# A change to a kernel

A Trainium2 kernel in Tile for eight cores. Each change is traced through the code before it is run; then its result is given, and at the end why.

## The inputs

From the reference program:

~~~python
kernel_name = 'mk_hybrid_d1_jaxref_r4_710573'
~~~

The reference program's inputs, by name, type and shape, before any split over the cores:

~~~text
L0_attn_a_x: bfloat16 [16, 512, 256]
L0_attn_a_in_proj_w: bfloat16 [256, 1024]
L0_attn_a_in_proj_b: bfloat16 [1024]
L0_attn_a_conv_w: bfloat16 [512, 1, 4]
L0_attn_a_conv_b: bfloat16 [512]
L0_attn_a_x_proj_w: bfloat16 [512, 544]
L0_attn_a_x_proj_b: bfloat16 [544]
L0_attn_a_dt_proj_w: bfloat16 [16, 512]
L0_attn_a_dt_proj_b: bfloat16 [512]
L0_attn_a_D: bfloat16 [512]
L0_attn_a_out_proj_w: bfloat16 [512, 256]
L0_attn_a_out_proj_b: bfloat16 [256]
L0_attn_b_w_q: bfloat16 [256, 256]
L0_attn_b_w_k: bfloat16 [256, 256]
L0_attn_b_w_v: bfloat16 [256, 256]
L0_ffn_Wr: bfloat16 [256, 8]
L0_ffn_W1: bfloat16 [8, 256, 1024]
L0_ffn_b1: bfloat16 [8, 1024]
L0_ffn_W2: bfloat16 [8, 1024, 256]
L0_ffn_b2: bfloat16 [8, 256]
~~~

## The kernel

This version passes the check below. Lines that stand in the diff are not repeated here, as marked.

~~~python
import concourse.bass as bass
from concourse import mybir
BF = mybir.dt.bfloat16
F32 = mybir.dt.float32
ALU = mybir.AluOpType
AF = mybir.ActivationFunctionType
AX = mybir.AxisListType
DM, DI, NS, T, NB = 256, 512, 16, 512, 2
E, H, CAP = 8, 1024, 80
EPS = 1e-5
BIG = 30000.0
def input_shard_spec():
    return {"L0_attn_a_x": (("core_a", "core_b", "hbm"), None, None)}
class K:
    turn = 0
    tags, sfx = ["mA", "mB"], "A"
    def __init__(self, tc, ins, out):
        self.tc, self.nc, self.ins, self.out = tc, tc.nc, {k: v[:] for k, v in ins.items()}, out[:]
    def mm(self, out, lhsT, rhs, start=True, stop=True):
        self.nc.tensor.matmul(out, lhsT, rhs, start=start, stop=stop, skip_group_check=True)
    def act(self, out, in_, func, **kw):
        self.nc.scalar.activation(out, in_, func, **kw)
    def ptag(self):
        self.turn += 1
        return self.tags[self.turn % len(self.tags)]
    def ps(self):
        return self.psum.tile([128, 512], F32, name="mm", tag=self.ptag())
    def psb(self):
# ... lines 29 to 39 stand in the diff
        A = "L0_attn_a_"
        ld = nc.sync.dma_start
        self.x_in = []
        for b in range(NB):
            self.x_in.append(self.big.tile([128, 2, 2, DM], BF, name=f"xin{b}"))
        def load_x(b, eng):
            src = ins[A + "x"][b].rearrange("(h p r) c -> p r h c", h=2, p=128, r=2)
# ... lines 47 to 60 stand in the diff
        nc.scalar.dma_start(out=rows[12:16, :], in_=ins[A + "x_proj_b"][32:544].rearrange("(r p) -> r p", p=128))
        nc.scalar.dma_start(out=rows[16:20, :], in_=ins[A + "dt_proj_b"].rearrange("(r p) -> r p", p=128))
        nc.scalar.dma_start(out=rows[20:24, :], in_=ins[A + "D"].rearrange("(r p) -> r p", p=128))
        nc.scalar.dma_start(out=rows[24:25, :], in_=ins[A + "x_proj_b"][0:128].rearrange("(r p) -> r p", p=128))
        load_x(1, nc.sync)
        self.w_xp = c.tile([128, 4, 544], BF, name="w_xp")
        ld(out=self.w_xp[:], in_=ins[A + "x_proj_w"].rearrange("(k p) n -> p k n", p=128))
        self.w_dt = c.tile([128, DI], BF, name="w_dt")
        nc.gpsimd.memset(self.w_dt[:], 0.0)
        ld(out=self.w_dt[0:16, :], in_=ins[A + "dt_proj_w"])
        self.bbp = c.tile([128, NS], BF, name="bbp")
        nc.gpsimd.memset(self.bbp[:], 0.0)
        ld(out=self.bbp[0:1, :], in_=ins[A + "x_proj_b"][16:32].rearrange("(o n) -> o n", o=1))
        self.nhalf = c.tile([128, 4], F32, name="nhalf")
        nc.gpsimd.memset(self.nhalf[:], -0.5)
        self.row0 = self.masked("row0", ALU.not_equal, 0, 0.0, 1.0, [[0, 128]])
        p = self.psb()
# ... lines 78 to 86 stand in the diff
                nc.gpsimd.tensor_scalar(self.cdiag[:, d, k, :], self.ident[:], cwf[:, d, k : k + 1], 0.0, ALU.mult, ALU.add)
    def setup2(self):
        nc, ins = self.nc, self.ins
        c = self.const
        A = "L0_attn_a_"
        ld = nc.sync.dma_start
        for d in range(4):
            nc.gpsimd.tensor_scalar(self.ddiag[:, d, :], self.ident[:], self.vec[:, 20 + d : 21 + d], 0.0, ALU.mult, ALU.add)
        self.w_out = c.tile([128, 4, DM], BF, name="w_out")
        ld(out=self.w_out[:], in_=ins[A + "out_proj_w"].rearrange("(k p) n -> p k n", p=128))
        self.opb = c.tile([128, DM], BF, name="opb")
        nc.gpsimd.memset(self.opb[:], 0.0)
# ... lines 99 to 111 stand in the diff
        self.w1 = self.big.tile([128, E, 2, H], BF, name="w1")
        for e in range(E):
            ld(out=self.w1[:, e], in_=ins["L0_ffn_W1"][e].rearrange("(k p) n -> p k n", p=128))
        self.lt = self.masked("lt", ALU.is_ge, 0, 0.0, 1.0, [[-1, 128]])
        self.le = self.masked("le", ALU.is_gt, 0, 0.0, 1.0, [[-1, 128]])
        self.ones = c.tile([128, 128], BF, name="ones")
# ... lines 118 to 128 stand in the diff
                for ck in range(2):
                    nc.tensor.transpose(p[:, dk * 256 + ck * 128 : dk * 256 + ck * 128 + 128], src[:, ck, dk * 128 : dk * 128 + 128], self.ident[:])
            nc.vector.tensor_copy(dst[:], p[:, 0:512].rearrange("p (a b) -> p a b", a=2))
        self.wqk = c.tile([128, 2, DM], BF, name="wqk")
        p = self.ps()
        for ck in range(2):
            for dk in range(2):
                self.mm(p[:, ck * 256 : ck * 256 + 256], wqT[:, dk, ck * 128 : ck * 128 + 128], wkT[:, dk, :], start=(ck == 0 and dk == 0), stop=(dk == 1))
        nc.vector.tensor_copy(self.wqk[:], p[:].rearrange("p (a b) -> p a b", a=2))
    def load_w2(self):
        self.w2 = []
        for e in range(E):
# ... lines 141 to 146 stand in the diff
        mv = pool.tile([128, 4, 2], F32, name="mv", tag="mv" + self.sfx)
        for j in range(4):
            nc.vector.bn_stats(st[:, j, :], x[:, j, :])
            nc.vector.bn_aggr(mv[:, j, :], st[:, j, :])
        rs = pool.tile([128, 4], F32, name="rs", tag="rs" + self.sfx)
        nc.vector.tensor_scalar(rs[:], mv[:, :, 1], EPS, None, ALU.add)
        nc.gpsimd.tensor_tensor(rs[:], rs[:], self.nhalf[:], ALU.pow)
        xn = pool.tile([128, 4, DM], BF, name="xn", tag="xn" + self.sfx, bufs=1)
# ... lines 155 to 161 stand in the diff
                nc.tensor.transpose(p[:, cc * 512 + j * 128 : cc * 512 + j * 128 + 128], xn[:, j, cc * 128 : cc * 128 + 128], self.ident[:])
        xnT = pool.tile([128, 2, T], BF, name="xnT", tag="xnT" + self.sfx, bufs=1)
        nc.vector.tensor_copy(xnT[:], p[:].rearrange("p (a b) -> p a b", a=2))
        return xn, xnT
    def buf(self, b, name, shape, off):
        if b == 0:
            return self.w2p.tile(shape, BF, name=name + "0", offset=off)
        tag = "xcs1" if off == 16384 else name + "1"
        return self.mp.tile(shape, BF, name=name + "1", tag=tag)
    def mamba_a(self, b):
        nc = self.nc
        m = self.mp
        S = self.st[b]
        x = self.x_in[b][:].rearrange("p r h c -> p (r h) c")
        xn, xnT = self.ln(x, self.sp)
# ... lines 177 to 187 stand in the diff
            taps = [[(1, 0), (0, 1), (1, 1), (0, 2)], [(0, 1), (1, 1), (0, 2), (1, 2)]]
            for r in range(2):
# ... lines 190 to 200 stand in the diff
        S = self.st[b]
        xcs = S["xcs"]
        xcf = xcs[:].rearrange("p d r k -> p d (r k)")
        p = self.ps()
        for k in range(4):
            self.mm(p[:], self.w_xp[:, k, 0:128], xcf[:, k, :], start=k == 0, stop=k == 3)
        ds = m.tile([128, T], BF, name="ds", tag="ds")
        nc.vector.tensor_scalar(ds[:], p[:], self.vec[:, 24:25], None, ALU.add)
        p = self.ps()
        for j in range(4):
            for k in range(4):
                self.mm(p[:, j * 16 : j * 16 + 16], xcf[:, k, j * 128 : j * 128 + 128], self.w_xp[:, k, 16:32], start=(j == 0 and k == 0), stop=False)
            self.mm(p[:, j * 16 : j * 16 + 16], self.row0[:], self.bbp[:], start=False)
        Bt = m.tile([128, 4, NS], BF, name="Bt", tag="Bt")
        nc.vector.tensor_copy(Bt[:], p[:, 0:64].rearrange("p (a b) -> p a b", a=4))
        Bs = m.tile([128, 2], F32, name="Bs", tag="Bs")
        nc.vector.tensor_reduce(Bs[:], Bt[:, 0:2, :], AX.X, ALU.add)
        dB = self.buf(b, "dB", [128, 4, NS, 128], 0)
        for j in range(4):
            nc.gpsimd.affine_select(out=dB[:, j], in_=Bt[:, j, :].unsqueeze(2).to_broadcast([128, NS, 128]), pattern=[[0, NS], [-1, 128]], compare_op=ALU.is_equal, fill=0.0, base=0, channel_multiplier=1)
# ... lines 221 to 238 stand in the diff
        vT = m.tile([128, 2, 2, DI], BF, name="vT", tag="vT", bufs=2)
        dT = m.tile([128, 2, DI], BF, name="dT", tag="dT", bufs=2)
        for r in range(3):
            p = self.psb()
            for h in range(2):
                for d in range(4):
                    src = v[:, d, r, h * 128 : h * 128 + 128] if r < 2 else dl[:, d, 1, h * 128 : h * 128 + 128]
                    nc.tensor.transpose(p[:, h * 512 + d * 128 : h * 512 + d * 128 + 128], src, self.ident[:])
            dst = vT[:, r] if r < 2 else dT[:]
            nc.vector.tensor_copy(dst, p[:].rearrange("p (a b) -> p a b", a=2))
        S.update(dB=dB, dS=dS, u=u, dl=dl, vT=vT, dT=dT)
    def mamba_c(self, b):
        nc = self.nc
        m = self.mp
        S = self.st[b]
        x, sz, dB, dS, u, dl, vT, dT = (S[k] for k in ("x", "sz", "dB", "dS", "u", "dl", "vT", "dT"))
        yg = self.buf(b, "yg", [128, 4, T], 16384)
        for dp in range(2):
            ys = []
            lam = m.tile([128, 2, 256], F32, name="lam", tag="lam")
            nc.vector.tensor_tensor(lam[:], dl[:, dp * 2 : dp * 2 + 2, 0, 0:256], dl[:, dp * 2 : dp * 2 + 2, 1, 0:256], ALU.add)
            nc.vector.memset(lam[:, :, 0:1], BIG)
            a1 = m.tile([128, 2, 256], BF, name="a1", tag="a1")
            self.act(a1[:], lam[:], AF.Exp, scale=-1.0)
            for dd in range(2):
                d = dp * 2 + dd
                y = self.psum.tile([128, 2, 256], F32, name="y", tag="y")
                self.mm(y[:].rearrange("p a b -> p (a b)"), self.ddiag[:, d, :], u[:, d, :], start=True, stop=False)
                for h in range(2):
# ... lines 268 to 277 stand in the diff
                nc.gpsimd.tensor_tensor(W[:], ee[:], vbc, ALU.mult)
                for i in range(2):
                    n = np_ * 2 + i
                    if i == 0:
                        self.act(ap[:, :, 0, :], lam[:], AF.Exp, scale=-float(n + 1))
                        nc.gpsimd.tensor_tensor(ap[:, :, 1, :], ap[:, :, 0, :], a1[:], ALU.mult)
                    self.act(ae[:, :, i, :], dl[:, dp * 2 : dp * 2 + 2, 0, 1:257], AF.Exp, scale=-float(n + 1))
                for dd in range(2):
                    d = dp * 2 + dd
                    c = self.psum.tile([128, 2, 256], F32, name="c", tag="c")
                    for h in range(2):
                        self.mm(c[:, :, h * 128 : h * 128 + 128], vT[:, 1, h, d * 128 : d * 128 + 128], dB[:, 2 + h, np_ * 2 : np_ * 2 + 2, :], start=h == 0, stop=False)
# ... lines 290 to 309 stand in the diff
                for d in range(4):
# ... lines 311 to 336 stand in the diff
        p = self.ps()
        first = True
        for r in range(2):
            for h in range(2):
                j = r * 2 + h
                terms = []
                for r2 in range(2):
                    if h == 1:
                        terms.append((self.ones, r2 * 2))
                    terms.append((self.le if r2 < r else self.lt, r2 * 2 + h))
                for i, (msk, j2) in enumerate(terms):
# ... lines 348 to 420 stand in the diff
                j = jp * 2 + jj
# ... lines 422 to 427 stand in the diff
                j = r * 2 + h
                nh = h + 1
                p = self.ps()
                pv = p[:].rearrange("p (r h k) -> p r h k", r=2, h=2)
                for cc in range(2):
# ... lines 433 to 456 stand in the diff
        with self.tc.collective(replica_groups=[list(range(8))], shared_outs=[every[:]], sems=1) as cc:
            (recv,) = cc.sems
            inc = cc.remote_dma_broadcast_einops(every[:], fin[:].rearrange("p a b -> p (a b)"), remote_sem=recv, repeat="R p f -> S p R f")
            cc.wait_inc(recv, inc, acquire=[every[:]])
        dst = self.out.rearrange("(R b) (h p r) c -> b r h p R c", b=NB, h=2, p=128, r=2)
        src = every[:].rearrange("p R (r h c) -> r h p R c", r=2, h=2)
# ... lines 463 to 508 stand in the diff
~~~

## The check

Each version is built for the chip and then run in the instruction-level simulator with its race detector on. The run must end, and the outputs must be finite and agree with the reference within bounds. A version can fail by a data race, a semaphore race, a deadlock, NaN or inf, wrong values, a read of memory that it has not written, or a refusal by the build. The simulator fills memory that was never written with NaN and refuses most reads of bytes that still belong to an earlier tile. Tile gives a tile its slot at its first write; tiles of one tag take their slots in the order in which the code first writes them, while other ready work may be reordered; a deadlock over slots is found when the kernel is built.

## Change 1, to the kernel above

~~~diff
--- before.py
+++ after.py
@@ -29,11 +29,16 @@
         return self.psum.tile([128, 1024], BF, name="mmb", tag=self.ptag())
     def masked(self, name, cmp, base, fill_in, fill, pat, shape=None, cm=1, dt=BF, src=None):
         nc = self.nc
-        t = self.const.tile(shape or [128, 128], dt, name=name)
+        t = src
         if src is None:
+            t = self.last = self.const.tile(shape or [128, 128], dt, name=name)
             nc.gpsimd.memset(t[:], fill_in)
         nc.gpsimd.affine_select(out=t[:], in_=t[:], pattern=pat, compare_op=cmp, fill=fill, base=base, channel_multiplier=cm)
         return t
+    def ft(self, name, shape, off, dt=BF):
+        return self.fp.tile(shape, dt, name=name, offset=off)
+    def st_(self, name, shape, dt=F32):
+        return self.sp.tile(shape, dt, name=name, tag=name + self.sfx, bufs=1)
     def setup(self):
         nc, ins = self.nc, self.ins
         c = self.const
@@ -47,14 +52,14 @@
             for r in range(2):
                 eng.dma_start(out=self.x_in[b][:, r, :, :], in_=src[:, r, :, :])
         load_x(0, nc.sync)
-        rows = self.tmp.tile([128, 128], BF, name="rows")
+        rows = self.ft("rows", [128, 128], 12288)
         nc.gpsimd.memset(rows[:], 0.0)
         self.ident = self.masked("ident", ALU.not_equal, 0, 0.0, 1.0, [[-1, 128]])
-        cw = self.tmp.tile([128, 4, 4], BF, name="cw")
+        cw = self.ft("cw", [128, 4, 4], 12544)
         nc.scalar.dma_start(out=rows[0:8, :], in_=ins[A + "in_proj_b"].rearrange("(r p) -> r p", p=128))
         nc.scalar.dma_start(out=cw[:], in_=ins[A + "conv_w"].rearrange("(d p) o k -> p d (o k)", p=128))
         nc.scalar.dma_start(out=rows[8:12, :], in_=ins[A + "conv_b"].rearrange("(r p) -> r p", p=128))
-        self.w_in = self.tmp.tile([128, 2, 2 * DI], BF, name="w_in")
+        self.w_in = self.ft("w_in", [128, 2, 2 * DI], 0)
         win = ins[A + "in_proj_w"].rearrange("(k p) n -> p k n", p=128)
         ld(out=self.w_in[:, :, 0:512], in_=win[:, :, 0:512])
         ld(out=self.w_in[:, :, 512:1024], in_=win[:, :, 512:1024])
@@ -78,9 +83,9 @@
         nc.tensor.transpose(p[:, 0:128], rows[:], self.ident[:])
         self.vec = c.tile([128, 32], F32, name="vec")
         nc.vector.tensor_copy(self.vec[:], p[:, 0:32])
-        cwf = self.tmp.tile([128, 4, 4], F32, name="cwf")
+        cwf = self.ft("cwf", [128, 4, 4], 12576, F32)
         nc.vector.tensor_copy(cwf[:], cw[:])
-        self.cdiag = self.tmp.tile([128, 4, 4, 128], BF, name="cdiag")
+        self.cdiag = self.ft("cdiag", [128, 4, 4, 128], 4096)
         self.ddiag = c.tile([128, 4, 128], BF, name="ddiag")
         for d in range(4):
             for k in range(4):
@@ -99,13 +104,22 @@
         ld(out=self.opb[0:1, :], in_=ins[A + "out_proj_b"].rearrange("(o n) -> o n", o=1))
         self.w_r = c.tile([128, 2, E], BF, name="w_r")
         ld(out=self.w_r[:], in_=ins["L0_ffn_Wr"].rearrange("(k p) n -> p k n", p=128))
-        self.b1p = c.tile([128, E, 128], BF, name="b1p")
-        nc.gpsimd.memset(self.b1p[:], 0.0)
-        ld(out=self.b1p[0:8, :, :], in_=ins["L0_ffn_b1"].rearrange("e (k p) -> k e p", p=128))
-        self.b2p = c.tile([128, DM], BF, name="b2p")
-        nc.gpsimd.memset(self.b2p[:], 0.0)
-        ld(out=self.b2p[0:8, :], in_=ins["L0_ffn_b2"])
-        self.w_q, self.w_k = [self.tmp.tile([128, 2, DM], BF, name=f"w_{n}") for n in "qk"]
+        rows = self.ft("rowsB", [128, 128], 12800)
+        nc.gpsimd.memset(rows[:], 0.0)
+        ld(out=rows[0:64, :], in_=ins["L0_ffn_b1"].rearrange("e (k p) -> (e k) p", p=128))
+        for cc in range(2):
+            ld(out=rows[64 + 8 * cc : 72 + 8 * cc, :], in_=ins["L0_ffn_b2"][:, cc * 128 : cc * 128 + 128])
+        p = self.psb()
+        nc.tensor.transpose(p[:, 0:128], rows[:], self.ident[:])
+        self.b1 = c.tile([128, E, 8], F32, name="b1")
+        nc.vector.tensor_copy(self.b1[:], p[:, 0:64].rearrange("p (a b) -> p a b", a=E))
+        self.b1h = c.tile([128, E, 8], BF, name="b1h")
+        nc.vector.tensor_copy(self.b1h[:], p[:, 0:64].rearrange("p (a b) -> p a b", a=E))
+        self.nb1 = c.tile([128, E, 8], F32, name="nb1")
+        nc.vector.tensor_scalar(self.nb1[:], self.b1[:], -1.0, None, ALU.mult)
+        self.b2 = c.tile([128, 2, E], F32, name="b2")
+        nc.vector.tensor_copy(self.b2[:], p[:, 64:80].rearrange("p (a b) -> p a b", a=2))
+        self.w_q, self.w_k = [self.ft(f"w_{n}", [128, 2, DM], 8192 + 1024 * i) for i, n in enumerate("qk")]
         self.w_v = c.tile([128, 2, DM], BF, name="w_v")
         for n, t in zip("qkv", (self.w_q, self.w_k, self.w_v)):
             ld(out=t[:], in_=ins[f"L0_attn_b_w_{n}"].rearrange("(k p) n -> p k n", p=128))
@@ -118,11 +132,12 @@
         nc.gpsimd.memset(self.ones[:], 1.0)
         self.negl = self.masked("negl", ALU.is_ge, 0, 0.0, -1e9, [[-1, 128]])
         self.negs = self.masked("negs", ALU.is_gt, 0, 0.0, -1e9, [[-1, 128]])
-        self.ind = self.masked("ind", ALU.not_equal, 0, 0.0, 1.0, [[-1, 8], [0, CAP]], shape=[128, 8, CAP])
+        self.masked("emask", ALU.is_ge, 0, 1.0, 0.0, [[128, 5], [-CAP, E]], shape=[128, 5, E])
+        self.emask = self.masked("emask", ALU.is_ge, CAP - 1, 1.0, 0.0, [[-128, 5], [CAP, E]], shape=[128, 5, E], cm=-1, src=self.last)
         self.iota1 = c.tile([128, CAP], BF, name="iota1")
         nc.gpsimd.iota(self.iota1[:], pattern=[[1, CAP]], base=1, channel_multiplier=0, allow_small_or_imprecise_dtypes=True)
-        wqT = self.tmp.tile([128, 2, DM], BF, name="wqT")
-        wkT = self.tmp.tile([128, 2, DM], BF, name="wkT")
+        wqT = self.ft("wqT", [128, 2, DM], 10240)
+        wkT = self.ft("wkT", [128, 2, DM], 11264)
         for src, dst in ((self.w_q, wqT), (self.w_k, wkT)):
             p = self.psb()
             for dk in range(2):
@@ -141,6 +156,12 @@
             t = self.w2p.tile([128, 8, DM], BF, name=f"w2_{e}", offset=e * 4096)
             self.nc.sync.dma_start(out=t[:], in_=self.ins["L0_ffn_W2"][e].rearrange("(k p) n -> p k n", p=128))
             self.w2.append(t)
+        p = self.ps()
+        for e in range(E):
+            for cc in range(2):
+                for hc in range(4, 8):
+                    self.mm(p[:, cc * 8 + e : cc * 8 + e + 1], self.w2[e][:, hc, cc * 128 : cc * 128 + 128], self.b1h[:, e, hc : hc + 1], start=(e == 0 and cc == 0 and hc == 4), stop=hc == 7)
+        self.nc.vector.tensor_tensor(self.b2[:], self.b2[:], p[:, 0:16].rearrange("p (a b) -> p a b", a=2), ALU.add)
     def ln(self, x, pool):
         nc = self.nc
         st = pool.tile([128, 4, 6], F32, name="st", tag="st" + self.sfx)
@@ -155,7 +176,7 @@
         nm = pool.tile([128, 4], F32, name="nm", tag="nm" + self.sfx)
         nc.vector.scalar_tensor_tensor(nm[:], mv[:, :, 0], -1.0, rs[:], ALU.mult, ALU.mult)
         for j in range(4):
-            nc.gpsimd.tensor_scalar(xn[:, j, :], x[:, j, :], rs[:, j : j + 1], nm[:, j : j + 1], ALU.mult, ALU.add)
+            nc.vector.tensor_scalar(xn[:, j, :], x[:, j, :], rs[:, j : j + 1], nm[:, j : j + 1], ALU.mult, ALU.add)
         p = self.psb()
         for cc in range(2):
             for j in range(4):
@@ -177,11 +198,12 @@
         xcs = self.buf(b, "xcs", [128, 4, 2, 256], 16384)
         sz = self.buf(b, "sz", [128, 4, T], 20480)
         S.update(x=x, xcs=xcs, sz=sz)
+        yield
         for d in range(4):
             p = self.ps()
             for cc in range(2):
                 self.mm(p[:], self.w_in[:, cc, d * 128 : d * 128 + 128], xnT[:, cc, :], start=cc == 0, stop=cc == 1)
-            xp = self.rp.tile([128, 2, 258], BF, name="xp", tag="xp")
+            xp = self.mp.tile([128, 2, 258], BF, name="xp", tag="xp")
             nc.gpsimd.memset(xp[:, :, 0:2], 0.0)
             nc.vector.tensor_scalar(xp[:, :, 2:258], p[:].rearrange("p (a b) -> p a b", a=2), self.vec[:, d : d + 1], None, ALU.add)
             q = self.ps()
@@ -190,11 +212,13 @@
                 for k, (sr, off) in enumerate(taps[r]):
                     self.mm(q[:, r * 256 : r * 256 + 256], self.cdiag[:, d, k, :], xp[:, sr, off : off + 256], start=(r == 0 and k == 0), stop=k == 3)
             self.act(xcs[:, d, :, :], q[:].rearrange("p (a b) -> p a b", a=2), AF.Silu, bias=self.vec[:, 8 + d : 9 + d])
+            yield
         for d in range(4):
             p = self.ps()
             for cc in range(2):
                 self.mm(p[:], self.w_in[:, cc, 512 + d * 128 : 512 + d * 128 + 128], xnT[:, cc, :], start=cc == 0, stop=cc == 1)
             self.act(sz[:, d, :], p[:], AF.Silu, bias=self.vec[:, 4 + d : 5 + d])
+            yield
     def mamba_b(self, b):
         nc = self.nc
         m = self.mp
@@ -221,18 +245,21 @@
         dS = m.tile([128, 2, 128], BF, name="dS", tag="dS", bufs=2)
         for h in range(2):
             nc.vector.tensor_scalar(dS[:, h, :], self.ident[:], Bs[:, h : h + 1], None, ALU.mult)
+        yield
         u = self.buf(b, "u", [128, 4, T], 24576)
         for d in range(4):
             p = self.ps()
             for k in range(4):
                 self.mm(p[:], self.w_xp[:, k, 32 + d * 128 : 32 + d * 128 + 128], xcf[:, k, :], start=k == 0, stop=k == 3)
             self.act(u[:, d, :], p[:], AF.Identity, bias=self.vec[:, 12 + d : 13 + d])
+        yield
         dl = self.buf(b, "dl", [128, 4, 2, 258], 28672)
         nc.gpsimd.memset(dl[:, :, :, 256:258], 0.0)
         for d in range(4):
             p = self.ps()
             self.mm(p[:], self.w_dt[:, d * 128 : d * 128 + 128], ds[:])
             self.act(dl[:, d, :, 0:256], p[:].rearrange("p (a b) -> p a b", a=2), AF.Softplus, bias=self.vec[:, 16 + d : 17 + d])
+        yield
         v = self.buf(b, "v", [128, 4, 2, 256], 16384)
         for d in range(4):
             nc.vector.tensor_tensor(v[:, d], dl[:, d, :, 0:256], u[:, d, :].rearrange("p (a b) -> p a b", a=2), ALU.mult)
@@ -268,10 +295,10 @@
                     self.mm(y[:, 0, h * 128 : h * 128 + 128], vT[:, 0, h, d * 128 : d * 128 + 128], dS[:, h, :], start=False, stop=False)
                 ys.append(y)
             for np_ in range(NS // 2):
-                ap = self.rp.tile([128, 2, 2, 256], BF, name="ap", tag="ap", bufs=3)
-                ae = self.rp.tile([128, 2, 2, 256], BF, name="ae", tag="ae", bufs=3)
-                W = self.rp.tile([128, 2, 2, 256], BF, name="W", tag="W", bufs=3)
-                ee = self.rp.tile([128, 2, 2, 256], BF, name="ee", tag="ee")
+                ap = self.mp.tile([128, 2, 2, 256], BF, name="ap", tag="ap", bufs=3)
+                ae = self.mp.tile([128, 2, 2, 256], BF, name="ae", tag="ae", bufs=3)
+                W = self.mp.tile([128, 2, 2, 256], BF, name="W", tag="W", bufs=3)
+                ee = self.mp.tile([128, 2, 2, 256], BF, name="ee", tag="ee")
                 for i in range(2):
                     self.act(ee[:, i], dT[:, :, dp * 256 : dp * 256 + 256], AF.Exp, scale=-float(np_ * 2 + i + 1))
                 vbc = vT[:, 0, :, dp * 256 : dp * 256 + 256].unsqueeze(1).to_broadcast([128, 2, 2, 256])
@@ -290,20 +317,22 @@
                     for i in range(2):
                         for h in range(2):
                             self.mm(c[:, i, h * 128 : h * 128 + 128], W[:, i, h, dd * 128 : dd * 128 + 128], dB[:, h, np_ * 2 + i, :], start=False, stop=(i == 1 and h == 1))
-                    hh = self.rp.tile([128, 2, 256], BF, name="hh", tag="hh", bufs=3)
+                    hh = self.mp.tile([128, 2, 256], BF, name="hh", tag="hh", bufs=3)
                     nc.vector.tensor_tensor_scan(hh[:].rearrange("p a b -> p (a b)"), ap[:, dd].rearrange("p a b -> p (a b)"), c[:].rearrange("p a b -> p (a b)"), 0.0, ALU.mult, ALU.add)
-                    g = self.rp.tile([128, 2, 256], BF, name="g", tag="g", bufs=3)
+                    g = self.mp.tile([128, 2, 256], BF, name="g", tag="g", bufs=3)
                     nc.vector.tensor_tensor(g[:], ae[:, dd], hh[:], ALU.mult)
                     last = np_ == NS // 2 - 1
                     for i in range(2):
                         self.mm(ys[dd][:, 1, :], self.ident[:], hh[:, i, :], start=False, stop=False)
                         self.mm(ys[dd][:, 0, 1:256], self.ident[:], g[:, i, 0:255], start=False, stop=last and i == 1)
+                yield
             for dd in range(2):
                 d = dp * 2 + dd
                 nc.vector.tensor_tensor(yg[:, d, :], ys[dd][:].rearrange("p a b -> p (a b)"), sz[:, d, :], ALU.mult)
         xr = self.big.tile([128, 4, DM], F32, name=f"xr{b}")
+        S["xr"] = xr
         for jp in range(2):
-            p = self.ps()
+            p = self.psum.tile([128, 512], F32, name="o", tag="c")
             for jj in range(2):
                 j = jp * 2 + jj
                 o = p[:, jj * 256 : jj * 256 + 256]
@@ -311,26 +340,26 @@
                     self.mm(o, yg[:, d, j * 128 : j * 128 + 128], self.w_out[:, d, :], start=(jj == 0 and d == 0), stop=False)
                 self.mm(o, self.row0[:], self.opb[:], start=False)
             nc.vector.tensor_tensor(xr[:, jp * 2 : jp * 2 + 2, :], x[:, jp * 2 : jp * 2 + 2, :], p[:].rearrange("p (a b) -> p a b", a=2), ALU.add)
-        return xr
+        yield
     def moe(self, xr, out=None):
         nc = self.nc
-        s, f = self.sp, self.fp
-        xn, xnT = self.ln(xr, s)
+        xn, xnT = self.ln(xr, self.sp)
+        yield
         p = self.ps()
         for j in range(4):
             for cc in range(2):
                 self.mm(p[:, j * 8 : j * 8 + 8], xnT[:, cc, j * 128 : j * 128 + 128], self.w_r[:, cc, :], start=(j == 0 and cc == 0), stop=cc == 1)
-        lg = s.tile([128, 4, E], F32, name="lg", tag="lg")
+        lg = self.st_("lg", [128, 4, E], F32)
         nc.vector.tensor_copy(lg[:], p[:, 0:32].rearrange("p (a b) -> p a b", a=4))
-        m8 = s.tile([128, 4, 8], F32, name="m8", tag="m8")
+        m8 = self.st_("m8", [128, 4, 8], F32)
         for j in range(4):
             nc.vector.max(m8[:, j, :], lg[:, j, :])
-        sel = s.tile([128, 4, E], BF, name="sel", tag="sel")
+        sel = self.st_("sel", [128, 4, E], BF)
         nc.vector.tensor_tensor(sel[:], lg[:], m8[:, :, 1:2].to_broadcast([128, 4, E]), ALU.is_ge)
-        ex = s.tile([128, 4, E], F32, name="ex", tag="ex")
+        ex = self.st_("ex", [128, 4, E], F32)
         nc.vector.tensor_tensor(ex[:], lg[:], m8[:, :, 0:1].to_broadcast([128, 4, E]), ALU.subtract)
         self.act(ex[:], ex[:], AF.Exp)
-        sm = s.tile([128, 4], F32, name="sm", tag="sm")
+        sm = self.st_("sm", [128, 4], F32)
         nc.vector.tensor_reduce(sm[:], ex[:], AX.X, ALU.add)
         nc.vector.reciprocal(sm[:], sm[:])
         nc.vector.tensor_tensor(ex[:], ex[:], sm[:].unsqueeze(2).to_broadcast([128, 4, E]), ALU.mult)
@@ -348,73 +377,93 @@
                     self.mm(p[:, j * 8 : j * 8 + 8], msk[:], sel[:, j2, :], start=first, stop=i == len(terms) - 1)
                     first = False
         pos = p[:, 0:32].rearrange("p (a b) -> p a b", a=4)
-        kp = s.tile([128, 4, E], F32, name="kp", tag="kp")
+        kp = self.st_("kp", [128, 4, E], F32)
         nc.vector.scalar_tensor_tensor(kp[:], pos, float(CAP), sel[:], ALU.is_lt, ALU.mult)
-        q1 = s.tile([128, 4, E], BF, name="q1", tag="q1")
+        q1 = self.st_("q1", [128, 4, E], BF)
         nc.vector.scalar_tensor_tensor(q1[:], pos, 1.0, kp[:], ALU.add, ALU.mult)
-        pk = s.tile([128, 4, E], BF, name="pk", tag="pk")
+        pk = self.st_("pk", [128, 4, E], BF)
         nc.vector.tensor_tensor(pk[:], ex[:], kp[:], ALU.mult)
-        S = f.tile([128, 4, E, CAP], BF, name="S", tag="S")
+        S = self.ft("S", [128, 4, E, CAP], 2560)
         nc.vector.tensor_tensor(S[:].rearrange("p a b c -> p (a b) c"), self.iota1[:].unsqueeze(1).to_broadcast([128, 32, CAP]), q1[:].rearrange("p a b -> p (a b)").unsqueeze(2).to_broadcast([128, 32, CAP]), ALU.is_equal)
-        bT = f.tile([128, 2, E, CAP], BF, name="bT", tag="bT")
+        yield
+        bT = self.ft("bT", [128, 2, E, CAP], 0)
         for cc in range(2):
             for eh in range(2):
                 p = self.ps()
                 for j in range(4):
                     self.mm(p[:, 0:320], xn[:, j, cc * 128 : cc * 128 + 128], S[:, j, eh * 4 : eh * 4 + 4, :], start=j == 0, stop=j == 3)
                 self.act(bT[:, cc, eh * 4 : eh * 4 + 4, :], p[:, 0:320].rearrange("p (a b) -> p a b", a=4), AF.Copy)
-        p = self.ps()
-        for e in range(E):
+        yield
+        Sf = S[:].rearrange("p j e c -> p j (e c)")
+        p = self.ps()
+        for k in range(5):
             for j in range(4):
-                self.mm(p[0:CAP, e : e + 1], S[:, j, e, :], pk[:, j, e : e + 1], start=(e == 0 and j == 0), stop=j == 3)
-        gt = s.tile([128, E], F32, name="gt", tag="gt")
-        nc.vector.tensor_copy(gt[0:CAP, :], p[0:CAP, 0:E])
-        ST = f.tile([128, E, T], BF, name="ST", tag="ST")
-        for e2 in range(4):
+                self.mm(p[:, k * 8 : k * 8 + 8], Sf[:, j, k * 128 : k * 128 + 128], pk[:, j, :], start=(k == 0 and j == 0), stop=j == 3)
+        gm = self.st_("gm", [128, 5, E])
+        nc.vector.tensor_tensor(gm[:], p[:, 0:40].rearrange("p (a b) -> p a b", a=5), self.emask[:], ALU.mult)
+        gt = self.st_("gt", [128, 5])
+        nc.vector.tensor_reduce(gt[:], gm[:], AX.X, ALU.add)
+        ST = self.ft("ST", [128, 5, T], 7680)
+        for k0 in (0, 2, 4):
+            nk = min(2, 5 - k0)
             p = self.psb()
-            for ee in range(2):
+            for k in range(nk):
                 for j in range(4):
-                    nc.tensor.transpose(p[0:CAP, ee * 512 + j * 128 : ee * 512 + j * 128 + 128], S[:, j, e2 * 2 + ee, :], self.ident[:])
-            nc.vector.tensor_copy(ST[0:CAP, e2 * 2 : e2 * 2 + 2, :], p[0:CAP, :].rearrange("p (a b) -> p a b", a=2))
-        ys = f.tile([128, E, DM], BF, name="ys", tag="S")
-        for e in range(E):
-            hs = self.rp.tile([128, 8, CAP], BF, name="hs", tag="hs")
-            for hf in range(2):
-                p = self.ps()
-                self.mm(p[:, 0:320], self.b1p[:, e, :], self.ind[:, hf * 4 : hf * 4 + 4, :], start=True, stop=False)
-                for hq in range(4):
-                    hc = hf * 4 + hq
-                    for cc in range(2):
-                        self.mm(p[:, hq * 80 : hq * 80 + 80], self.w1[:, e, cc, hc * 128 : hc * 128 + 128], bT[:, cc, e, :], start=False, stop=cc == 1)
-                src = p[:, 0:320].rearrange("p (a b) -> p a b", a=4)
-                if hf == 0:
-                    self.act(hs[:, 0:4, :], src, AF.Relu)
-                else:
-                    nc.vector.tensor_scalar(hs[:, 4:8, :], src, 0.0, None, ALU.max)
-            p = self.ps()
-            self.mm(p[0:CAP, 0:DM], self.ind[:, e, :], self.b2p[:], start=True, stop=False)
-            for hc in range(8):
-                self.mm(p[0:CAP, 0:DM], hs[:, hc, :], self.w2[e][:, hc, :], start=False, stop=hc == 7)
-            self.act(ys[0:CAP, e, :], p[0:CAP, 0:DM], AF.Copy, scale=gt[0:CAP, e : e + 1])
+                    nc.tensor.transpose(p[:, k * 512 + j * 128 : k * 512 + j * 128 + 128], Sf[:, j, (k0 + k) * 128 : (k0 + k) * 128 + 128], self.ident[:])
+            nc.vector.tensor_copy(ST[:, k0 : k0 + nk, :], p[:, 0 : nk * 512].rearrange("p (a b) -> p a b", a=nk))
+        yield
+        ys = self.ft("ys", [128, 5, DM], 2560)
+        yT = self.ft("yT", [128, 2, E, CAP], 5120)
+        yTf = yT[:].rearrange("p a e c -> p a (e c)")
+        for es, ks in (((0, 1, 2), (0,)), ((3, 4, 5), (1, 2)), ((6, 7), (3, 4))):
+            py = self.ps()
+            pyv = py[:, 0 : len(es) * 160].rearrange("p (e a c) -> p e a c", a=2, c=CAP)
+            for ei, e in enumerate(es):
+                hs = self.ft("hs", [128, 8, CAP], 19968 + 1280 * (e % 2))
+                for hf in range(2):
+                    p = self.ps()
+                    for hq in range(4):
+                        hc = hf * 4 + hq
+                        for cc in range(2):
+                            self.mm(p[:, hq * 80 : hq * 80 + 80], self.w1[:, e, cc, hc * 128 : hc * 128 + 128], bT[:, cc, e, :], start=(hq == 0 and cc == 0), stop=cc == 1)
+                    if hf == 0:
+                        for hq in range(4):
+                            self.act(hs[:, hq, :], p[:, hq * 80 : hq * 80 + 80], AF.Relu, bias=self.b1[:, e, hq : hq + 1])
+                    else:
+                        nc.vector.tensor_tensor(hs[:, 4:8, :], p[:, 0:320].rearrange("p (a b) -> p a b", a=4), self.nb1[:, e, 4:8].unsqueeze(2).to_broadcast([128, 4, CAP]), ALU.max)
+                for cc in range(2):
+                    for hc in range(8):
+                        self.mm(pyv[:, ei, cc, :], self.w2[e][:, hc, cc * 128 : cc * 128 + 128], hs[:, hc, :], start=(ei == 0 and cc == 0 and hc == 0), stop=hc == 7)
+                yield
+            ne = len(es)
+            nc.vector.tensor_tensor(yT[:, :, es[0] : es[0] + ne, :].rearrange("p a e c -> p e a c"), pyv, self.b2[:, :, es[0] : es[0] + ne].rearrange("p a e -> p e a").unsqueeze(3).to_broadcast([128, ne, 2, CAP]), ALU.add)
+            p = self.psb()
+            for i, k in enumerate(ks):
+                for cc in range(2):
+                    nc.tensor.transpose(p[:, i * 256 + cc * 128 : i * 256 + cc * 128 + 128], yTf[:, cc, k * 128 : k * 128 + 128], self.ident[:])
+            for i, k in enumerate(ks):
+                self.act(ys[:, k, :], p[:, i * 256 : i * 256 + 256], AF.Copy, scale=gt[:, k : k + 1])
+            yield
         for jp in range(2):
             p = self.ps()
             for jj in range(2):
                 j = jp * 2 + jj
-                for e in range(E):
-                    self.mm(p[:, jj * 256 : jj * 256 + 256], ST[0:CAP, e, j * 128 : j * 128 + 128], ys[0:CAP, e, :], start=(jj == 0 and e == 0), stop=e == 7)
+                for k in range(5):
+                    self.mm(p[:, jj * 256 : jj * 256 + 256], ST[:, k, j * 128 : j * 128 + 128], ys[:, k, :], start=(jj == 0 and k == 0), stop=k == 4)
             dst = xr if out is None else out
             nc.vector.tensor_tensor(dst[:, jp * 2 : jp * 2 + 2, :], xr[:, jp * 2 : jp * 2 + 2, :], p[:].rearrange("p (a b) -> p a b", a=2), ALU.add)
+        yield
     def attn(self, xr):
         nc = self.nc
-        s, f = self.sp, self.fp
-        xn, xnT = self.ln(xr, s)
-        qT = f.tile([128, 2, T], BF, name="qT", tag="bT")
+        xn, xnT = self.ln(xr, self.sp)
+        yield
+        qT = self.ft("qT", [128, 2, T], 0)
         for ck in range(2):
             p = self.ps()
             for cc in range(2):
                 self.mm(p[:], self.wqk[:, cc, ck * 128 : ck * 128 + 128], xnT[:, cc, :], start=cc == 0, stop=cc == 1)
             self.act(qT[:, ck, :], p[:], AF.Copy)
-        vv = f.tile([128, 4, DM], BF, name="vv", tag="S")
+        vv = self.ft("vv", [128, 4, DM], 2560)
         for jp in range(2):
             p = self.ps()
             for jj in range(2):
@@ -422,6 +471,7 @@
                 for cc in range(2):
                     self.mm(p[:, jj * 256 : jj * 256 + 256], xnT[:, cc, j * 128 : j * 128 + 128], self.w_v[:, cc, :], start=(jj == 0 and cc == 0), stop=cc == 1)
             nc.vector.tensor_copy(vv[:, jp * 2 : jp * 2 + 2, :], p[:].rearrange("p (a b) -> p a b", a=2))
+        yield
         kv = xnT[:].rearrange("p a (r h k) -> p a r h k", r=2, h=2)
         for r in range(2):
             for h in range(2):
@@ -433,24 +483,25 @@
                     self.mm(pv[:, :, 0:nh, :], qT[:, cc, j * 128 : j * 128 + 128], kv[:, cc, :, 0:nh, :], start=cc == 0, stop=False)
                 for r2 in range(2):
                     self.mm(pv[:, r2, h, :], self.ident[:], (self.negl if r2 <= r else self.negs)[:], start=False, stop=r2 == 1)
-                mx = s.tile([128, 1], F32, name="mx", tag="mx")
+                mx = self.sp.tile([128, 1], F32, name="mx", tag="mx" + self.sfx)
                 nc.vector.tensor_reduce(mx[:], pv[:, :, 0:nh, :], AX.XYZ, ALU.max)
                 nc.vector.tensor_scalar(mx[:], mx[:], -1.0 / 16.0, None, ALU.mult)
-                pe = f.tile([128, 2, 2, 128], BF, name="pe", tag="pe", bufs=2)
-                sm = s.tile([128, 1], F32, name="asm", tag="asm")
+                pe = self.ft("pe", [128, 2, 2, 128], 15872 + 1024 * (j % 2))
+                sm = self.sp.tile([128, 1], F32, name="asm", tag="asm" + self.sfx)
                 self.act(pe[:, :, 0:nh, :], pv[:, :, 0:nh, :], AF.Exp, scale=1.0 / 16.0, bias=mx[:], accum_out=sm[:])
                 nc.vector.reciprocal(sm[:], sm[:])
                 pt = self.psb()
                 blocks = [(r2, h2) for r2 in range(2) for h2 in range(nh)]
                 for i, (r2, h2) in enumerate(blocks):
                     nc.tensor.transpose(pt[:, i * 128 : i * 128 + 128], pe[:, r2, h2, :], self.ident[:])
-                pT = f.tile([128, 4, 128], BF, name="pT", tag="pT", bufs=2)
+                pT = self.ft("pT", [128, 4, 128], 17920 + 1024 * (j % 2))
                 n = len(blocks)
                 nc.vector.tensor_copy(pT[:, 0:n, :], pt[:, 0 : n * 128].rearrange("p (a b) -> p a b", a=n))
                 o = self.ps()
                 for i, (r2, h2) in enumerate(blocks):
                     self.mm(o[:, 0:DM], pT[:, i, :], vv[:, r2 * 2 + h2, :], start=i == 0, stop=i == n - 1)
                 nc.vector.scalar_tensor_tensor(xr[:, j, :], o[:, 0:DM], sm[:], xr[:, j, :], ALU.mult, ALU.add)
+                yield
     def gather(self, b, fin):
         nc = self.nc
         every = self.gp.tile([128, 8, 4 * DM], BF, name=f"every{b}", tag="every")
@@ -463,46 +514,65 @@
         for r in range(2):
             for h in range(2):
                 (nc.sync if r else nc.scalar).dma_start(out=dst[b, r, h], in_=src[r, h])
+    def rest(self, b):
+        xr = self.st[b]["xr"]
+        yield from self.moe(xr)
+        yield from self.attn(xr)
+        fin = self.sp.tile([128, 4, DM], BF, name=f"fin{b}", bufs=1)
+        yield from self.moe(xr, out=fin)
+        self.st[b]["fin"] = fin
+    def step(self, strm, n=1):
+        gen, self.tags, self.sfx, pool = strm
+        if pool is not None:
+            self.fp = pool
+        for _ in range(n):
+            try:
+                next(gen)
+            except StopIteration:
+                return False
+        return True
+    def drain(self, strm):
+        while self.step(strm):
+            pass
     def run(self):
         tc = self.tc
         self.st = [{}, {}]
-        ALLT = ["mA", "mB", "c", "y"]
+        ALLT, LO, HI = ["mA", "mB", "c", "y"], ["mA", "mB"], ["c", "y"]
         with (
             tc.sbuf_pool(name="const", bufs=1) as self.const,
             tc.sbuf_pool(name="big", bufs=1) as self.big,
             tc.sbuf_pool(name="sp", bufs=2) as self.sp,
-            tc.sbuf_pool(name="rp", bufs=2) as self.rp,
             tc.sbuf_pool(name="w2p", bufs=1) as self.w2p,
+            tc.sbuf_pool(name="fp", bufs=1) as fp,
             tc.psum_pool(name="psum", bufs=2) as self.psum,
         ):
+            self.fp = fp
             with tc.sbuf_pool(name="mp", bufs=1) as self.mp:
-                with tc.sbuf_pool(name="tmp", bufs=1) as self.tmp:
-                    self.tags, self.sfx = ALLT, "A"
-                    self.setup()
-                    self.mamba_a(0)
-                    self.mamba_a(1)
-                    self.mamba_b(0)
-                    self.tags = ["mA"]
-                    self.setup2()
-                with tc.sbuf_pool(name="fp", bufs=1, reuse_waits="tile") as self.fp:
-                    xr = [self.mamba_c(0)]
-                    self.load_w2()
-                    self.mamba_b(1)
-                    fin = []
-                    self.tags, self.sfx = ["mB"], "B"
-                    self.moe(xr[0])
-                    self.attn(xr[0])
-                    fin.append(self.sp.tile([128, 4, DM], BF, name="fin", tag="fin", bufs=1))
-                    self.moe(xr[0], out=fin[0])
-                    self.tags, self.sfx = ["mA"], "A"
-                    xr.append(self.mamba_c(1))
-            with tc.sbuf_pool(name="fp2", bufs=1, reuse_waits="tile") as self.fp, tc.sbuf_pool(name="gp", bufs=1, reuse_waits="tile") as self.gp:
-                    self.gather(0, fin[0])
-                    self.tags, self.sfx = ALLT, "B"
-                    self.moe(xr[1])
-                    self.attn(xr[1])
-                    fin.append(self.sp.tile([128, 4, DM], BF, name="fin", tag="fin", bufs=1))
-                    self.moe(xr[1], out=fin[1])
-                    self.gather(1, fin[1])
+                self.tags, self.sfx = ALLT, "A"
+                self.setup()
+                self.drain((self.mamba_a(0), ALLT, "A", fp))
+                self.drain((self.mamba_b(0), ALLT, "A", fp))
+                self.drain((self.mamba_a(1), LO, "B", fp))
+                c0 = (self.mamba_c(0), HI, "A", fp)
+                self.step(c0, 4)
+                self.tags = LO
+                self.setup2()
+                b1 = (self.mamba_b(1), LO, "B", fp)
+                while self.step(c0, 2):
+                    self.step(b1)
+                self.drain(b1)
+                self.tags = LO
+                self.load_w2()
+                c1 = (self.mamba_c(1), HI, "A", fp)
+                r0 = (self.rest(0), LO, "B", fp)
+                while self.step(c1):
+                    self.step(r0)
+            with tc.sbuf_pool(name="fp2", bufs=1, reuse_waits="tile") as fp2, tc.sbuf_pool(name="gp", bufs=2, reuse_waits="tile") as self.gp:
+                r1 = (self.rest(1), HI, "A", fp2)
+                while self.step(r0):
+                    self.step(r1)
+                self.gather(0, self.st[0]["fin"])
+                self.drain((r1[0], ALLT, "A", fp2))
+                self.gather(1, self.st[1]["fin"])
 def kernel(tc, ins, outs):
     K(tc, ins, outs[0]).run()
~~~

### Trace

1. The diff, hunk by hunk.
 - `masked` gains a working `src`; `ft` places tiles of pool `fp` at fixed byte offsets; `st_` makes single-buffered `sp` tiles tagged with the suffix.
 - `setup`: `rows`, `cw`, `w_in`, `cwf`, `cdiag` move from `tmp` to `fp` offsets.
 - `setup2`: `b1p`/`b2p` give way to `rowsB`, a transpose, `b1`, `b1h`, `nb1`, `b2`; `w_q`, `w_k`, `wqT`, `wkT` move to `fp`; `ind` gives way to `emask`.
 - `load_w2`: 64 one-column matmuls into one PSUM bank, added to `b2`.
 - `ln`: the normalisation moves from GpSimd to VectorE.
 - `mamba_a`, `mamba_b`, `mamba_c`: `yield`s; `rp` tiles move to `mp`; `o` takes tag `c`; `xr` goes into `self.st[b]`.
 - `moe`: 640 slots packed into 5 blocks of 128, output transposed, `ft` offsets throughout.
 - `attn`: `ft` offsets, suffixed tags, `yield`s.
 - `rest`, `step`, `drain`, `run`: two streams interleaved, with PSUM tags `LO`/`HI`.

2. `masked`: does the second `emask` call act on the first tile? The first sets `self.last` to a tile memset to 1.0, and keeps p + 128k - 80e >= 0. The second passes `src=self.last`, skips the memset and keeps 79 - p - 128k + 80e >= 0. For k=0, e=1 that leaves p in 80..127; for k=1, e=1 it leaves p in 0..31; for k=4, e=7 it leaves p in 48..127. Each row belongs to exactly one expert, so the mask is right.

3. `fp` offsets in setup. `w_in` 0..4096, `cdiag` 4096..8192 (4*4*128*2), `w_q` 8192..9216, `w_k` ..10240, `wqT` ..11264, `wkT` ..12288, `rows` 12288..12544, `cw` ..12576, `cwf` ..12640, `rowsB` 12800..13056. Nothing overlaps here.

4. `fp` offsets in `moe`. `bT` 0..2560, `S` 2560..7680, `ST` 7680..12800, `hs` 19968..22528. `ys` (2560..5120) and `yT` (5120..7680) cover `S`. Is `S` still needed then? Its last readers are the `gm` matmuls and the `ST` transposes, both written before `yT`'s first write, and Tile tracks accesses. `pe` 15872..17920 and `pT` 17920..19968 end where `hs` begins.

5. Bias algebra. For `hf == 1`, `hs` holds max(h, -b1) = relu(h + b1) - b1, so the second layer lacks W2 times b1 over chunks 4..7. `load_w2` runs `for hc in range(4, 8)` and adds exactly that to `b2`. Row e*8+k of `rowsB` becomes column e*8+k, matching `b1[:, e, k]`; rows 64+8cc+e match `b2[:, cc, e]`.

6. Accumulation in `load_w2`: `start` is true only at e=0, cc=0, hc=4. The Trainium skill's page on PSUM says that this clears the written bits of the whole bank in the quadrants written, so each later column overwrites first and then adds. The same form appears in `py`, with 480 columns for three experts, under 512.

7. PSUM tags. Four tags with two buffers fill eight banks. `mamba_c` uses only explicit `y` and `c`, while its partner stream uses `LO`. In the tail `r1` runs on `HI` and `r0` on `LO`. No stream takes a bank from a tag the other is using.

8. Now `run`, by hand. `setup()` runs, then `mamba_a(0)`, `mamba_b(0)` and `mamba_a(1)` are drained. Then come `c0 = (self.mamba_c(0), HI, "A", fp)`, `self.step(c0, 4)`, `self.tags = LO`, `self.setup2()`. Previously `self.setup2()` stood before `self.mamba_c(0)`. The first part of `mamba_c(0)` therefore now precedes `setup2`. Question: does that part read anything that `setup2` produces?

9. The four steps of `c0`. `mamba_c` yields once per `np_`, so step 1 runs the head of dp=0 with np_=0, and steps 2 to 4 run np_=1, 2, 3. The operands of the head:
 - `x`, `sz`, `dB`, `dS`, `u`, `dl`, `vT`, `dT`: from `mamba_a(0)`/`mamba_b(0)`, already written.
 - `self.ident`: from `setup`.
 - `self.ddiag[:, d, :]`, d=0 then d=1, in `self.mm(y[:].rearrange("p a b -> p (a b)"), self.ddiag[:, d, :], u[:, d, :], start=True, stop=False)`.

10. Who writes `ddiag`? `setup` only creates it: `self.ddiag = c.tile([128, 4, 128], BF, name="ddiag")`. The loop that follows ends in `nc.gpsimd.tensor_scalar(self.cdiag[:, d, k, :], ...)`, which fills `cdiag` only. The one write is the first loop of `setup2`: `nc.gpsimd.tensor_scalar(self.ddiag[:, d, :], self.ident[:], self.vec[:, 20 + d : 21 + d], 0.0, ALU.mult, ALU.add)`.

11. Could an unseen line write it earlier? Lines 78 to 86 stand in the diff: transpose, `vec`, its copy, `cwf`, its copy, `cdiag`, `ddiag`, and the two `for` lines. None writes `ddiag`. Could scheduling rescue the read? Dependencies follow the order in which the code traces accesses; the matmul comes first, so the later write becomes a write after a read and is placed behind it. The tile also has no slot before its first write. The matmul for d=0 thus takes as weights a tile that nothing has written, on every schedule.

12. Other `setup2` products in those four steps: `w_out` and `opb` are read only at the end of `c0`, after `setup2`. For dp=1 the first head comes at step 9, also after. The fault is confined to `ddiag[:, 0, :]` and `ddiag[:, 1, :]`, which suffices.

13. Remaining places, briefly. `load_w2` overwrites `w2p` only after `c0` has ended and `b1` is drained. `self.st[1]["xr"]` is set inside `c1`, which finishes before `r1` starts. `fin0` is stored when `r0` ends, before `gather(0, ...)`. The `ln` move to VectorE has SBUF operands with fp32 pointer scalars, which is legal.

14. Weighing. The arithmetic of the new MoE and the offsets hold. The certain fault is the reordering: `self.step(c0, 4)` issues the `ddiag` matmul before `setup2` fills that tile. If such a read were let through, NaN would follow in `y`, but the read itself is met first. The forecast is a read of memory never written.

Verdict before the run: it reads memory that it has not written, or goes out of bounds (chance of passing: 4 in 100).

### Result

The version read memory that it had not written, or went out of bounds.

~~~text
concourse.bass_interp.WorkerFailure: Worker process crashed during simulation: 1 (exit code 1), 2 (exit code 1), 3 (exit code 1), 4 (exit code 1), 5 (exit code 1), 6 (exit code 1), 7 (exit code 1), 8 (exit code 1)
Worker 1 raised RuntimeError: Attempt to read data for sbuf tensor ddiag_161 (id: 20) accessed memory that's uninitialized
(The other workers' errors are in this exception's `raised`, and on stderr.)
~~~

## Trying a fix

Step 10 found it: `ddiag_161` in Worker 1's message is the tile that `setup` only creates and `setup2` fills, after `self.step(c0, 4)`. The repair must trace the fill before that step; moving only its loop into `setup` keeps the new interleaving.

~~~diff
--- before.py
+++ after.py
@@ -91,4 +91,6 @@
             for k in range(4):
                 nc.gpsimd.tensor_scalar(self.cdiag[:, d, k, :], self.ident[:], cwf[:, d, k : k + 1], 0.0, ALU.mult, ALU.add)
+        for d in range(4):
+            nc.gpsimd.tensor_scalar(self.ddiag[:, d, :], self.ident[:], self.vec[:, 20 + d : 21 + d], 0.0, ALU.mult, ALU.add)
     def setup2(self):
         nc, ins = self.nc, self.ins
@@ -96,6 +98,4 @@
         A = "L0_attn_a_"
         ld = nc.sync.dma_start
-        for d in range(4):
-            nc.gpsimd.tensor_scalar(self.ddiag[:, d, :], self.ident[:], self.vec[:, 20 + d : 21 + d], 0.0, ALU.mult, ALU.add)
         self.w_out = c.tile([128, 4, DM], BF, name="w_out")
         ld(out=self.w_out[:], in_=ins[A + "out_proj_w"].rearrange("(k p) n -> p k n", p=128))
~~~

All four slices of `ddiag` are now written in `setup`, from `ident` and `vec`, which are both filled there, so the matmuls of `c0` wait for a real write. No tile, byte or PSUM bank is added. The remaining risk is a second fault in the interleaved streams or the packed MoE, which the early stop would have hidden; tags, offsets and the other `setup2` products were found in order, so a pass is likely. Chance of passing: 85 in 100.

The patched version passed the check.

The pass confirms that filling `ddiag` in `setup` removes the read, and that no second fault in the simulated run lay behind it; the patched version was not run on a chip. It cures the fault. It keeps the four steps of `c0` ahead of `setup2`, and gives up only the later place of four small GpSimd instructions, which now precede `mamba_a(0)`. Calling `self.setup2()` before `self.step(c0, 4)` would be another place, at the cost of that order (not run).

## Why change 1 failed

The rule is that a matmul may not take as weights a tile that nothing has written, and it comes from the check. Before the change, `self.setup2()` stood ahead of `self.mamba_c(0)` in `run`, and that call order protected the matmul.

A chip would be harmed too: by the code, the matmul multiplies `u` by whatever SBUF held and adds the D term wrongly for half of the channels of `b` = 0; `mamba_c(1)` starts after `setup2` (not run).

The trace in hindsight. The forecast was right. Steps 8 to 11 decided it: four steps of `c0` come before `setup2`, and step 11 goes through lines 78 to 86 and finds no other write. Recounted, `w_in` and `cdiag` take 4096 bytes each, `S` ends at 7680, `ST` at 12800 and `hs` at 22528, and the dp=1 head does fall at step 9. The patched version keeps the new `emask`, bias algebra, offsets and tag split, so its pass supports the closures of steps 2 to 7 in the simulator. The NaN in `y` of step 14 was not run.

To carry over. When a generator is started before a setup call that used to precede it, list every operand up to the pause and find its first write in the code already traced; creating a tile there is not writing it.
